# A change to a kernel

A Trainium2 kernel in Tile for eight cores. Each change is traced through the code before it is run; then its result is given, and at the end why.

## The inputs

From the reference program:

~~~python
kernel_name = 'mk_prb_d1_jaxref_r4_55c6e7'
~~~

The reference program's inputs, by name, type and shape, before any split over the cores:

~~~text
L0_attn_hidden_states: bfloat16 [4, 2048, 256]
L0_attn_Wq: bfloat16 [256, 256]
L0_attn_Wk: bfloat16 [256, 256]
L0_attn_Wv: bfloat16 [256, 256]
L0_attn_conv_q: bfloat16 [256, 4]
L0_attn_conv_k: bfloat16 [256, 4]
L0_attn_conv_v: bfloat16 [256, 4]
L0_attn_W_init: bfloat16 [1, 16, 16, 16]
L0_attn_ln_gamma: bfloat16 [16]
L0_attn_ln_beta: bfloat16 [16]
L0_attn_Wg: bfloat16 [256, 256]
L0_attn_Wo: bfloat16 [256, 256]
L0_ffn_Wr: bfloat16 [256, 16]
L0_ffn_br: bfloat16 [16]
L0_ffn_W1: bfloat16 [16, 256, 256]
L0_ffn_b1: bfloat16 [16, 256]
L0_ffn_g1: bfloat16 [16, 256]
L0_ffn_be1: bfloat16 [16, 256]
L0_ffn_W2: bfloat16 [16, 256, 256]
L0_ffn_b2: bfloat16 [16, 256]
~~~

## The kernel

This version passes the check below. Parts that the changes do not touch are left out, as marked.

~~~python
import numpy as np
import ml_dtypes
import concourse.bass as bass
import concourse.tile as tile
from concourse import mybir
BF = mybir.dt.bfloat16
F = mybir.dt.float32
F16 = mybir.dt.float16
U16 = mybir.dt.uint16
U32 = mybir.dt.uint32
I32 = mybir.dt.int32
ACT = mybir.ActivationFunctionType
ALU = mybir.AluOpType
AX = mybir.AxisListType
NT = 8
NTOK = 1024
E = 16
CAP = 192
HI = CAP // 16
NS = E * CAP
HS = CAP // 2
def input_shard_spec():
    return {}
def _consts():
    p = np.arange(128)
    ident = np.eye(128)
# ... lines 27 to 32 left out
    iota = np.tile(np.arange(16)[None, :], (128, 1))
    iotah = np.tile(np.arange(E * HI)[None, :], (128, 1))
# ... lines 35 to 43 left out
def kernel(tc, ins, outs):
    nc = tc.nc
    V, S, G, T, SY = nc.vector, nc.scalar, nc.gpsimd, nc.tensor, nc.sync
    g = lambda n: ins["L0_" + n]
    x_all = g("attn_hidden_states").rearrange("b l d -> (b l) d")
    pid = nc.partition_id()
# ... lines 50 to 61 left out
    ):
        def ps(name, tag, dt=F):
            n = 512 if dt == F else 1024
            return PS.tile([128, n], dt, name=name, tag=tag, bufs={"x": 4, "f": 3, "st": 1}[tag])
        xt = P.tile([128, NT, 256], BF, name="xt")
        xr = x_all.rearrange("(r t p) d -> p r t d", r=8, p=128)
        for i in range(4):
            SY.dma_start(out=xt[:, 2 * i:2 * i + 2], in_=xr[:, bass.ds(pid, 1), 2 * i:2 * i + 2, :].rearrange("p r t d -> p (r t) d"))
        xh = P.tile([3, 256], BF, name="xh")
        xr2 = x_all.rearrange("(r l) d -> r l d", r=8)
        SY.dma_start(out=xh[:], in_=xr2[bass.ds((pid + 7) % 8, 1), 1021:1024, :].rearrange("r l d -> (r l) d"))
        flag = P.tile([128, 1], F, name="flag")
        SY.dma_start(out=flag[:], in_=fl_d[bass.ds(pid, 1)].rearrange("r p o -> (r p) o"))
        w1m = P.tile([128, 4, 256], BF, name="w1m")
        SY.dma_start(out=w1m[:], in_=g("ffn_W1")[bass.ds(pid * 2, 2)].rearrange("e (k p) h -> p (e k) h", p=128))
        cbt = P.tile([128, cb.shape[1]], BF, name="cbt")
        S.dma_start(out=cbt[:], in_=cb_d[:])
        C = {}
# ... lines 80 to 83 left out
        cft = P.tile([128, cf.shape[1]], F, name="cft")
# ... lines 85 to 88 left out
        ident = C["ident"]
# ... lines 90 to 92 left out
        for n in "kvq":
            cvw[n] = P.tile([128, 2, 4], BF, name="cvw" + n)
        for n in ("k", "v", "q", "g", "o"):
            wnat[n] = P.tile([128, 2, 256], BF, name="wn_" + n)
        wr = P.tile([128, 2, 16], BF, name="wr")
        brb = P.tile([128, 16], BF, name="brb")
        S.dma_start(out=cvw["k"][:], in_=g("attn_conv_k").rearrange("(c p) j -> p c j", p=128))
        S.dma_start(out=wnat["k"][:], in_=g("attn_Wk").rearrange("(c p) i -> p c i", p=128))
        S.dma_start(out=wr[:], in_=g("ffn_Wr").rearrange("(c p) e -> p c e", p=128))
        S.dma_start(out=cft[:], in_=cf_d[:])
        SY.dma_start(out=brb[:], in_=g("ffn_br")[:].partition_broadcast(128))
        for n in ("v", "q"):
            SY.dma_start(out=wnat[n][:], in_=g("attn_W" + n).rearrange("(c p) i -> p c i", p=128))
            SY.dma_start(out=cvw[n][:], in_=g("attn_conv_" + n).rearrange("(c p) j -> p c j", p=128))
        b1r = P.tile([16, 256], BF, name="b1r")
        SY.dma_start(out=b1r[:], in_=g("ffn_b1")[:, :])
        gbr = P.tile([32, 256], BF, name="gbr")
        SY.dma_start(out=gbr[0:16, :], in_=g("ffn_g1")[:, :])
        SY.dma_start(out=gbr[16:32, :], in_=g("ffn_be1")[:, :])
        for n in ("g", "o"):
            SY.dma_start(out=wnat[n][:], in_=g("attn_W" + n).rearrange("(c p) i -> p c i", p=128))
        w0c = P.tile([128, 2, 16], BF, name="w0c")
        SY.dma_start(out=w0c[:], in_=g("attn_W_init").rearrange("o (c h) d v -> (o h d) c v", c=2))
        gb16 = P.tile([16, 2], BF, name="gb16")
        SY.dma_start(out=gb16[:, 0:1], in_=g("attn_ln_gamma").rearrange("(d o) -> d o", o=1))
        SY.dma_start(out=gb16[:, 1:2], in_=g("attn_ln_beta").rearrange("(d o) -> d o", o=1))
        b2r = P.tile([128, 256], BF, name="b2r")
        b1c = P.tile([128, 256], BF, name="b1c")
        id32 = P.tile([128, E * HI], F16, name="id32")
        G.memset(b2r[:], 0.0)
        G.memset(b1c[:], 0.0)
        G.memset(id32[:], 0.0)
        SY.dma_start(out=b2r[0:16, :], in_=g("ffn_b2")[:, :])
        w2 = P.tile([128, E, 2, 256], BF, name="w2")
        for e in range(0, E, 4):
            SY.dma_start(out=w2[:, e:e + 4], in_=g("ffn_W2")[e:e + 4].rearrange("e (k p) h -> p e k h", p=128))
        diag = {}
        for n in "kvq":
            cvf[n] = P.tile([128, 2, 4], F, name="cvf" + n)
            G.tensor_copy(cvf[n][:], cvw[n][:])
            G.tensor_scalar(cvf[n][:, :, 3], cvf[n][:, :, 3], 1.0, None, op0=ALU.add)
            diag[n] = P.tile([128, 2, 4, 128], BF, name="diag" + n)
            for c in range(2):
                for j in range(4):
                    G.tensor_scalar(diag[n][:, c, j], ident, cvf[n][:, c, j:j + 1], None, op0=ALU.mult)
        def rsqrt_ops(out, v, iters=2, tag="rs"):
            shp = list(v.shape)
            ti = W.tile(shp, I32, name="rs_i", tag=tag + "i", bufs=2)
            y = W.tile(shp, F, name="rs_y", tag=tag + "y", bufs=2)
            a = W.tile(shp, F, name="rs_a", tag=tag + "a", bufs=2)
# ... lines 143 to 150 left out
        def braid(*lists):
            n = max(len(l) for l in lists)
            for i in range(n):
                for l in lists:
                    if i < len(l):
                        l[i]()
        out_r = outs[0].rearrange("b l d -> (b l) d").rearrange("(r t p) d -> p r t d", r=8, p=128)
        ET = mybir.EngineType
        with tc.manual_schedule(engines={ET.PE, ET.Activation, ET.DVE}):
            st = P.tile([128, NT, 6], F, name="st")
            mv = P.tile([128, NT, 2], F, name="mv")
            ve = P.tile([128, NT], F, name="ve")
            rs = P.tile([128, NT], F, name="rs")
            xn = P.tile([128, NT, 256], BF, name="xn", tag="sq")
            xrT = P.tile([128, NT, 2, 128], BF, name="xrT", tag="xo")
            xnT = P.tile([128, 1032, 2], BF, name="xnT")
# ... lines 167 to 170 left out
            sth = P.tile([3, 6], F, name="sth")
            mvh = P.tile([3, 2], F, name="mvh")
            veh = P.tile([3, 1], F, name="veh")
            rsh = P.tile([3, 1], F, name="rsh")
            xnh = P.tile([3, 256], BF, name="xnh")
# ... lines 176 to 190 left out
            def wtrans(n):
                pt = ps("ptw", "x", BF)
                for a in range(2):
                    for b in range(2):
                        T.transpose(pt[:, a * 256 + b * 128:a * 256 + (b + 1) * 128], wnat[n][:, b, a * 128:(a + 1) * 128], ident)
                wT[n] = P.tile([128, 2, 256], BF, name="wT_" + n)
                S.activation(wT[n][:].rearrange("p a o -> p (a o)"), pt[:, 0:512], ACT.Copy)
# ... lines 198 to 224 left out
            for n in "kvq":
                act[n] = P.tile([128, 2, NTOK], BF, name=n + "T")
                pre[n] = P.tile([128, 2, 1028], BF, name="pre" + n, tag="pre", bufs=2)
            def proj_halo(n):
                ph = ps("ph", "x")
                for oc in range(2):
                    for ic in range(2):
                        T.matmul(ph[:, oc * 4:oc * 4 + 3], lhsT=wT[n][:, ic, oc * 128:(oc + 1) * 128], rhs=xnT[:, 0:3, ic], start=(ic == 0), stop=(ic == 1))
                S.activation(pre[n][:, :, 0:3], ph[:, 0:8].rearrange("p (c q) -> p c q", c=2)[:, :, 0:3], ACT.Copy)
            def proj(n, oc, hf):
                pp = ps("pp", "x")
                for ic in range(2):
                    T.matmul(pp[:], lhsT=wT[n][:, ic, oc * 128:(oc + 1) * 128], rhs=xnT[:, 3 + hf * 512:3 + (hf + 1) * 512, ic], start=(ic == 0), stop=(ic == 1))
                S.activation(pre[n][:, oc, 3 + hf * 512:3 + (hf + 1) * 512], pp[:], ACT.Copy)
            def conv(n, oc, hf):
                pc = ps("pc", "x")
                for j in range(4):
                    T.matmul(pc[:], lhsT=diag[n][:, oc, j], rhs=pre[n][:, oc, hf * 512 + j:hf * 512 + j + 512], start=(j == 0), stop=(j == 3))
                S.activation(act[n][:, oc, hf * 512:(hf + 1) * 512], pc[:], ACT.Silu)
# ... lines 244 to 247 left out
            wsum = P.tile([128, 16], F, name="wsum")
            V.tensor_copy(wsum[:], pl[:, 128:144])
            L = P.tile([128, NT, 16], F, name="L")
# ... lines 251 to 255 left out
            mx = P.tile([128, NT, 8], F, name="mx")
            mi = P.tile([128, NT, 8], U32, name="mi")
# ... lines 258 to 261 left out
            idxf = P.tile([128, 2, NT], F, name="idxf")
            V.tensor_copy(idxf[:].rearrange("p k t -> p t k"), mi[:, :, 0:2])
            ex = P.tile([128, NT, 16], F, name="ex")
            e2 = P.tile([128, NT], F, name="e2")
            V.tensor_tensor(ex[:], L[:], mx[:, :, 0:1].to_broadcast(b3), op=ALU.subtract)
            V.tensor_tensor(e2[:], mx[:, :, 1], mx[:, :, 0], op=ALU.subtract)
            oh = P.tile([128, 2 * NT, 16], BF, name="oh")
# ... lines 269 to 271 left out
            M = P.tile([128, NT, 16], BF, name="M")
            V.tensor_tensor(M[:], oh[:, 0:NT], oh[:, NT:2 * NT], op=ALU.add)
            S.activation(ex[:], ex[:], ACT.Exp)
            S.activation(e2[:], e2[:], ACT.Exp)
            pr = ps("pr", "f")
            T.matmul(pr[:, 0:128], lhsT=C["tri"], rhs=M[:].rearrange("p t e -> p (t e)"), start=True, stop=True)
            for i in range(NT - 1):
                T.matmul(pr[:, (i + 1) * 16:128].rearrange("p (t e) -> p t e", e=16), lhsT=C["ones"], rhs=M[:, i:i + 1, :].to_broadcast([128, NT - 1 - i, 16]), start=False, stop=True, skip_group_check=True)
            w1c = P.tile([128, 8, 4, 256], BF, name="w1c", tag="w1c")
            w1s = P.tile([128, 4], F, name="w1s")
            w1x = P.tile([128, 4, 256], BF, name="w1x")
            V.tensor_reduce(out=w1s[:], in_=w1m[:], op=ALU.add, axis=AX.X)
            b1s = P.tile([16, 1], F, name="b1s")
            V.tensor_reduce(out=b1s[:], in_=b1r[:], op=ALU.add, axis=AX.X)
            V.tensor_scalar(w1s[:], w1s[:], 1.0 / 256, None, op0=ALU.mult)
            rk4 = P.tile([128, 2, 128], F, name="rk4")
            V.tensor_tensor(rk4[:], oh[:].rearrange("p (k t) e -> p k (t e)", k=2), pr[:, 0:128].unsqueeze(1).to_broadcast([128, 2, 128]), op=ALU.mult)
            V.tensor_scalar(w1x[:, 0], w1m[:, 0], w1s[:, 0:1], None, op0=ALU.subtract)
            rank = P.tile([128, 16], F, name="rank")
            V.tensor_reduce(out=rank[:], in_=rk4[:].rearrange("p k (t e) -> p (k t) e", e=16), op=ALU.add, axis=AX.X)
            V.tensor_scalar(w1x[:, 1], w1m[:, 1], w1s[:, 1:2], None, op0=ALU.subtract)
            valid = P.tile([128, 16], F, name="valid")
            slot = P.tile([128, 16], F, name="slot")
            si = P.tile([128, 3, 16], I32, name="si")
# ... lines 296 to 301 left out
            sume = P.tile([128, NT], F, name="sume")
# ... lines 303 to 305 left out
            den = P.tile([128, NT], F, name="den")
            V.tensor_scalar(den[:], e2[:], 1.0, None, op0=ALU.add)
            V.tensor_scalar(sume[:], sume[:], 1e-9, None, op0=ALU.mult)
            lhf = P.tile([128, 2, 16], F, name="lhf")
            V.tensor_copy(lhf[:], si[:, 1:3])
            V.tensor_tensor(den[:], den[:], sume[:], op=ALU.max)
            wk = P.tile([128, 2, NT], F, name="wk")
            ohl = P.tile([128, 16, 16], BF, name="ohl")
            V.tensor_tensor(ohl[:], C["iota"].unsqueeze(1).to_broadcast(b4), lhf[:, 0].unsqueeze(2).to_broadcast(b4), op=ALU.is_equal)
            V.reciprocal(wk[:, 0], den[:])
            X = P.tile([128, 16, E * HI], BF, name="X", tag="xu")
            for kt in range(16):
                (G if kt % 4 == 3 else V).tensor_scalar(X[:, kt], C["iotah"], lhf[:, 1, kt:kt + 1], None, op0=ALU.is_equal)
                if kt == 1:
                    V.tensor_tensor(wk[:, 1], wk[:, 0], e2[:], op=ALU.mult)
            ohlt = P.tile([128, 16, 32], F16, name="ohlt")
            V.tensor_tensor(ohlt[:, :, 0:16].rearrange("p (k t) l -> p k t l", k=2), ohl[:].rearrange("p (k t) l -> p k t l", k=2), C["tokid"].unsqueeze(1).unsqueeze(3).to_broadcast([128, 2, NT, 16]), op=ALU.mult)
            V.tensor_tensor(ohlt[:, :, 16:32], ohl[:], wk[:].rearrange("p k t -> p (k t)").unsqueeze(2).to_broadcast(b4), op=ALU.mult)
            Y = P.tile([128, 16, 8], F, name="Y")
            V.tensor_tensor(Y[:], C["bm"].unsqueeze(1).to_broadcast([128, 16, 8]), slot[:].unsqueeze(2).to_broadcast([128, 16, 8]), op=ALU.mult)
            V.tensor_scalar(b1s[:], b1s[:], 1.0 / 256, None, op0=ALU.mult)
            V.tensor_scalar(b1c[0:16, :], b1r[:], b1s[:, 0:1], None, op0=ALU.subtract)
            with tc.collective(replica_groups=[list(range(8))], shared_outs=[w1c[:]], sems=1) as cc:
                cc.remote_dma_broadcast_einops(w1c[:].rearrange("p r a h -> p r (a h)"), w1x[:].rearrange("p a h -> p (a h)"), remote_sem=cc.sems[0], repeat="R p f -> S p R f")
                cc.wait_inc(cc.sems[0], 16, acquire=[w1c[:]])
            w1v = w1c[:].rearrange("p r (e k) h -> p (r e) k h", e=2)
            proj_halo("v")
            for q in quads:
# ... lines 334 to 336 left out
            sq["k"] = P.tile([128, 2, NTOK], BF, name="sqk", tag="sq", bufs=1)
# ... lines 338 to 345 left out
            sidx = P.tile([128, 130], U16, name="sidx")
# ... lines 347 to 353 left out
            idx = P.tile([128, E * HI], U16, name="idx")
# ... lines 355 to 358 left out
            xg = P.tile([128, NS, 2], BF, name="xg", tag="xy")
            xn32 = xnT[:].rearrange("p q c -> p (q c)").bitcast(U32)
            xg32 = xg[:].rearrange("p q c -> p (q c)").bitcast(U32)
            for gi in range(4):
                G.indirect_copy(xg32[:, gi * 768:(gi + 1) * 768], xn32[:, 3:3 + NTOK], idx[:, gi * 48:(gi + 1) * 48], True)
            pgt = ps("pgt", "f", BF)
            for c in range(2):
                T.transpose(pgt[:, c * 32:(c + 1) * 32], gbr[:, c * 128:(c + 1) * 128], ident[0:32, 0:32])
            gbt = P.tile([128, 2, 32], F, name="gbt")
            V.tensor_copy(gbt[:].rearrange("p c e -> p (c e)"), pgt[:, 0:64])
            ssq = {}
            def ssq_sum(n):
                psq = ps("psq", "f")
                for t in range(NT):
                    for c in range(2):
                        T.matmul(psq[:, t * 16 + c * 8:t * 16 + c * 8 + 8], lhsT=sq[n][:, c, t * 128:(t + 1) * 128], rhs=C["headsel"], start=True, stop=True)
                ssq[n] = P.tile([128, 128], F, name="ssq" + n)
                V.tensor_scalar(ssq[n][:], psq[:, 0:128], 1e-12, None, op0=ALU.add)
            ssq_sum("k")
            rk = P.tile([128, 128], F, name="rk")
# ... lines 379 to 381 left out
            w0s = P.tile([128, 2], F, name="w0s")
            w0f = P.tile([128, 2, 16], F, name="w0f")
            w0b = P.tile([128, 2, 128], BF, name="w0b")
# ... lines 385 to 389 left out
            wb = P.tile([128, E * HI, 16], BF, name="wb")
            def wbcast(lo):
                pw = ps("pw", "f")
                for j in range(2):
                    T.matmul(pw[:, j * 192:(j + 1) * 192], lhsT=ident[:, 16 + lo + j:17 + lo + j].to_broadcast([128, 128]), rhs=id32[:], start=True, stop=True)
                S.activation(wb[:, :, lo:lo + 2].rearrange("p h l -> p l h"), pw[:, 0:384].rearrange("p (l h) -> p l h", l=2), ACT.Copy)
            ktok = P.tile([128, NT, 256], BF, name="ktok")
            vtok = P.tile([128, NT, 256], BF, name="vtok")
# ... lines 398 to 413 left out
            um = P.tile([128, 256], BF, name="um")
            V.tensor_copy(um[:], pu[:, 0:256])
            uall = P.tile([128, 8, 256], BF, name="uall", tag="xu")
            with tc.collective(replica_groups=[list(range(8))], shared_outs=[uall[:]], sems=1) as cc:
                cc.remote_dma_broadcast_einops(uall[:], um[:], remote_sem=cc.sems[0], repeat="R p f -> S p R f")
                cc.wait_inc(cc.sems[0], 16, acquire=[uall[:]])
            sq["q"] = P.tile([128, 2, NTOK], BF, name="sqq", tag="sq", bufs=1)
            for c in range(2):
                G.tensor_tensor(sq["q"][:, c], act["q"][:, c], act["q"][:, c], op=ALU.mult)
            kT, qT = act["k"], act["q"]
            qp = P.tile([128, 2, 2, NTOK], BF, name="qp")
# ... lines 425 to 427 left out
            upar = P.tile([128, 256], BF, name="upar")
            sb0 = P.tile([128, 2, 128], BF, name="sb0")
            def get_sb0():
                V.tensor_scalar(upar[:], uall[:, bass.ds((pid // 2) * 2, 1), :].rearrange("p r f -> p (r f)"), flag[:, 0:1], None, op0=ALU.mult)
                V.tensor_tensor(sb0[:], upar[:].rearrange("p (c f) -> p c f", c=2), C["blk"].unsqueeze(1).to_broadcast([128, 2, 128]), op=ALU.mult)
                V.tensor_tensor(sb0[:], sb0[:], w0b[:], op=ALU.add)
            gbc = P.tile([128, 2], F, name="gbc")
            wog = P.tile([128, 2, 256], BF, name="wog")
            wob = P.tile([128, 2, 256], BF, name="wob")
            Mb = P.tile([128, 2, 256], BF, name="Mb")
            def late_weights():
                wtrans("g")
                wtrans("o")
                pgb = ps("pgb", "x")
                T.matmul(pgb[:, 0:2], lhsT=C["rep16"][0:16, :], rhs=gb16[:], start=True, stop=True)
                V.tensor_copy(gbc[:], pgb[:, 0:2])
                V.tensor_scalar(wog[:], wT["o"][:], gbc[:, 0:1], None, op0=ALU.mult)
                V.tensor_scalar(wob[:], wT["o"][:], gbc[:, 1:2], None, op0=ALU.mult)
            def late_m():
                pM = ps("pM", "x")
                for a in range(2):
                    for c in range(2):
                        T.matmul(pM[:, a * 256:(a + 1) * 256], lhsT=wnat["g"][:, c, a * 128:(a + 1) * 128], rhs=wob[:, c, :], start=(c == 0), stop=(c == 1))
                S.activation(Mb[:].rearrange("p a o -> p (a o)"), pM[:], ACT.Copy)
            yT = P.tile([128, NS + 8, 2], BF, name="yT")
            G.memset(yT[:, NS:NS + 8, :], 0.0)
            NP = E // 2
            hb, hsq, rr, rb, hn, gt, psv = {}, {}, {}, {}, {}, {}, {}
            def f_h(p):
                hb[p] = W.tile([128, 2, 2, CAP], BF, name="hb", bufs=4)
                hsq[p] = W.tile([128, 2, 2, CAP], BF, name="hsq", bufs=2)
                for j in range(2):
                    e = 2 * p + j
                    ph_ = ps("psh", "f")
                    for co in range(2):
                        dst = ph_[:, co * CAP:(co + 1) * CAP]
                        for k in range(2):
                            T.matmul(dst, lhsT=w1v[:, e, k, co * 128:(co + 1) * 128], rhs=xg[:, e * CAP:(e + 1) * CAP, k], start=(k == 0), stop=False)
                        T.matmul(dst, lhsT=b1c[:, co * 128:(co + 1) * 128], rhs=ident[:, e:e + 1].to_broadcast([128, CAP]), start=False, stop=True)
                    S.activation(hb[p][:, j].rearrange("p c s -> p (c s)"), ph_[:, 0:2 * CAP], ACT.Copy)
                    G.tensor_tensor(hsq[p][:, j], hb[p][:, j], hb[p][:, j], op=ALU.mult)
            def f_var(p):
                psv = ps("psv", "f")
                for j in range(2):
                    for s in range(2):
                        for co in range(2):
                            T.matmul(psv[0:HS, j * 2 + s:j * 2 + s + 1], lhsT=hsq[p][:, j, co, s * HS:(s + 1) * HS], rhs=C["inv"], start=(co == 0), stop=(co == 1))
                var = W.tile([HS, 4], F, name="var", bufs=2)
                rr[p] = W.tile([HS, 4], BF, name="rr", bufs=2)
                return [lambda: V.tensor_scalar(var[:], psv[0:HS, 0:4], 1e-5, None, op0=ALU.add)] + rsqrt_ops(rr[p][:], var[:], 2, tag="rsf")
            def f_rb(p):
                prr = ps("prr", "f")
                for j in range(4):
                    T.matmul(prr[:, j * HS:(j + 1) * HS], lhsT=rr[p][:, j:j + 1].to_broadcast([HS, 128]), rhs=ident[0:HS, 0:HS], start=True, stop=True)
                rb[p] = W.tile([128, 2, CAP], BF, name="rb", bufs=2)
                S.activation(rb[p][:].rearrange("p e s -> p (e s)"), prr[:, 0:2 * CAP], ACT.Copy)
            def f_hn(p):
                hn[p] = W.tile([128, 2, 2, CAP], BF, name="hn", bufs=3)
                V.tensor_tensor(hn[p][:], hb[p][:], rb[p][:].unsqueeze(2).to_broadcast([128, 2, 2, CAP]), op=ALU.mult)
                for j in range(2):
                    e = 2 * p + j
                    for co in range(2):
                        G.tensor_scalar(hn[p][:, j, co], hn[p][:, j, co], gbt[:, co, e:e + 1], gbt[:, co, 16 + e:17 + e], op0=ALU.mult, op1=ALU.add)
            def f_gelu(p):
                gt[p] = W.tile([128, 2, 2, CAP], BF, name="gt", bufs=2)
                S.activation(gt[p][:].rearrange("p e c s -> p (e c s)"), hn[p][:].rearrange("p e c s -> p (e c s)"), ACT.Gelu)
            def f_y(p, j):
                e = 2 * p + j
                py = ps("py", "f")
                for oc in range(2):
                    dst = py[:, oc * CAP:(oc + 1) * CAP]
                    for k in range(2):
                        T.matmul(dst, lhsT=w2[:, e, k, oc * 128:(oc + 1) * 128], rhs=gt[p][:, j, k, :], start=(k == 0), stop=False)
                    T.matmul(dst, lhsT=b2r[:, oc * 128:(oc + 1) * 128], rhs=ident[:, e:e + 1].to_broadcast([128, CAP]), start=False, stop=True)
                return lambda: V.tensor_tensor(yT[:, e * CAP:(e + 1) * CAP, :].rearrange("p s c -> p c s"), py[:, 0:2 * CAP].rearrange("p (c s) -> p c s", c=2), wb[:, e * HI:(e + 1) * HI, :].rearrange("p h l -> p (h l)").unsqueeze(1).to_broadcast([128, 2, CAP]), op=ALU.mult)
            pst = None
            osb = P.tile([128, NT, 256], BF, name="osb", tag="xo")
            osum = P.tile([128, NT, 16], F, name="osum")
            ro = P.tile([128, NT, 16], F, name="ro")
            zT = P.tile([128, NT, 2, 128], BF, name="zT")
            smk, snap, osq, z1 = {}, {}, {}, {}
            def a_s(u, half):
                if half == 0:
                    smk[u] = W.tile([128, 4, 2, 4, 64], BF, name="smk", bufs=2)
                pS = [ps("pS", "x") for _ in range(2)]
                for t2 in range(2):
                    for c in range(2):
                        for ab in range(2):
                            for i in range(2):
                                r = half * 2 + i
                                tok = (2 * u + t2) * 128 + ab * 64
                                col = t2 * 256 + c * 128
                                T.matmul(pS[i][ab * 64:(ab + 1) * 64, col:col + 128].rearrange("p (a q) -> p a q", a=2), lhsT=kT[32 * r:32 * r + 32, c, tok:tok + 64], rhs=qp[32 * r:32 * r + 32, c, :, tok:tok + 64], start=True, stop=True)
                return [lambda i=i: V.tensor_tensor(smk[u][:, half * 2 + i].rearrange("p t a q -> p (t a) q"), pS[i][:].rearrange("p (a q) -> p a q", a=8), C["cmask"].unsqueeze(1).to_broadcast([128, 8, 64]), op=ALU.mult) for i in range(2)]
            def a_snap(t, ab):
                def f():
                    snap[t, ab] = W.tile([128, 2, 128], BF, name="stb", bufs=5)
                    if not (t == 0 and ab == 0):
                        V.tensor_tensor(snap[t, ab][:], pst[:, 0:256].rearrange("p (c f) -> p c f", c=2), C["blk"].unsqueeze(1).to_broadcast([128, 2, 128]), op=ALU.mult)
                return f
            def a_state(t, ab):
                psl = slice(ab * 64, (ab + 1) * 64)
                for c in range(2):
                    T.matmul(pst[:, c * 128:(c + 1) * 128], lhsT=ktok[psl, t, c * 128:(c + 1) * 128], rhs=vtok[psl, t, c * 128:(c + 1) * 128], start=(t == 0 and ab == 0 and c == 0), stop=True, skip_group_check=True)
            def a_av(t):
                po = ps("po", "x")
                for c in range(2):
                    T.matmul(po[:, c * 128:(c + 1) * 128], lhsT=qT[:, c, t * 128:(t + 1) * 128], rhs=sb0[:, c], start=(c == 0), stop=True, skip_group_check=True)
                for ab in range(2):
                    if t == 0 and ab == 0:
                        continue
                    for c in range(2):
                        T.matmul(po[ab * 64:(ab + 1) * 64, c * 128:(c + 1) * 128], lhsT=qT[:, c, t * 128 + ab * 64:t * 128 + (ab + 1) * 64], rhs=snap[t, ab][:, c], start=False, stop=True, skip_group_check=True)
                for h in range(16):
                    c, r, par = h // 8, (h % 8) // 2, h % 2
                    for ab in range(2):
                        psl = slice(ab * 64, (ab + 1) * 64)
                        T.matmul(po[psl, h * 16:(h + 1) * 16], lhsT=smk[t // 2][psl, r, t % 2, c * 2 + par], rhs=vtok[psl, t, h * 16:(h + 1) * 16], start=False, stop=True, skip_group_check=True)
                S.activation(osb[:, t], po[:, 0:256], ACT.Copy)
                osq[t] = W.tile([128, 256], BF, name="osq", bufs=2)
                S.activation(osq[t][:], po[:, 0:256], ACT.Square, scale=0.25)
            def a_osum(t):
                return lambda: V.tensor_reduce(out=osum[:, t], in_=osq[t][:].rearrange("p (h d) -> p h d", h=16), op=ALU.add, axis=AX.X)
            def a_ro(u):
                sl = slice(2 * u, 2 * u + 2)
                return [lambda: V.tensor_tensor(osum[:, sl], osum[:, sl], ssq["q"][:, 2 * u * 16:(2 * u + 2) * 16].rearrange("p (t h) -> p t h", h=16), op=ALU.add)] + rsqrt_ops(ro[:, sl], osum[:, sl], 2, tag="rso")
            def a_z1(t):
                z1[t] = W.tile([128, 256], BF, name="z1", bufs=3)
                G.tensor_tensor(z1[t][:].rearrange("p (h d) -> p h d", h=16), osb[:, t].rearrange("p (h d) -> p h d", h=16), ro[:, t].unsqueeze(2).to_broadcast([128, 16, 16]), op=ALU.mult)
            def a_z(t):
                pg = ps("pg", "x")
                for c in range(2):
                    T.matmul(pg[:, 0:256], lhsT=xnT[:, 3 + t * 128:3 + (t + 1) * 128, c], rhs=wT["g"][:, c, :], start=(c == 0), stop=(c == 1))
                return lambda: V.tensor_tensor(z1[t][:], pg[:, 0:256], z1[t][:], op=ALU.mult)
            def a_zt(t):
                pz = ps("pz", "x", BF)
                for c in range(2):
                    T.transpose(pz[:, c * 128:(c + 1) * 128], z1[t][:, c * 128:(c + 1) * 128], ident)
                S.activation(zT[:, t].rearrange("p c q -> p (c q)"), pz[:, 0:256], ACT.Copy)
            chain = []
            chain2 = []
            for s in range(14):
                todo = []
                if 0 <= s - 8 < NT:
                    a_zt(s - 8)
                if 0 <= s - 3 < NT:
                    a_av(s - 3)
                p = s - 3
                if 0 <= p < NP:
                    f_gelu(p)
                p = s - 2
                if 0 <= p < NP:
                    f_rb(p)
                    todo.append(lambda p=p: f_hn(p))
                if s < NP:
                    f_h(s)
                u, half = divmod(s, 2)
                if u < 4:
                    todo += a_s(u, half)
                if s == 0:
                    pst = ps("pst", "st")
                if 0 <= s - 1 < NP:
                    chain += f_var(s - 1)
                if s == 1:
                    ssq_sum("q")
                    todo.append(lambda: V.tensor_scalar(ssq["q"][:], ssq["q"][:], 1e-5, None, op0=ALU.mult))
                    late_weights()
                if s == 2:
                    late_m()
                    todo.append(get_sb0)
                p = s - 3
                ys = []
                if 0 <= p < NP:
                    todo.append(f_y(p, 0))
                    todo.append(f_y(p, 1))
                t = s - 2
                if 0 <= t < NT:
                    todo.insert(1, a_snap(t, 0))
                    todo.insert(2, lambda t=t: a_state(t, 0))
                    todo.insert(4, a_snap(t, 1))
                    if t < NT - 1:
                        todo.insert(5, lambda t=t: a_state(t, 1))
                if 0 <= s - 4 < NT:
                    todo.append(a_osum(s - 4))
                if 0 <= s - 7 < NT:
                    a_z1(s - 7)
                    todo.append(a_z(s - 7))
                for f in todo:
                    f()
                    if chain:
                        chain.pop(0)()
                while chain:
                    chain.pop(0)()
                if s - 4 >= 0 and (s - 4) % 2 == 1 and (s - 4) // 2 < 4:
                    chain += a_ro((s - 4) // 2)
                    while chain:
                        chain.pop(0)()
            yg = P.tile([128, 2064, 2], BF, name="yg", tag="xy")
            y32 = yT[:].rearrange("p q c -> p (q c)").bitcast(U32)
            yg32 = yg[:].rearrange("p q c -> p (q c)").bitcast(U32)
            for a, n in ((0, 768), (768, 768), (1536, 528)):
                G.indirect_copy(yg32[:, a:a + n], y32, sidx[:, a // 16:(a + n) // 16], True)
            for s in range(14, 16):
                if s - 8 < NT:
                    a_zt(s - 8)
                if s - 7 < NT:
                    a_z1(s - 7)
                    a_z(s - 7)()
            oall4 = P.tile([128, 4, 8, 256], BF, name="oall4", tag="w1c")
            mine = [P.tile([128, 256], BF, name=f"mine{i}") for i in range(NT)]
            for t in range(NT):
                pf = ps("pf", "f")
                T.matmul(pf[:, 0:256], lhsT=ident, rhs=xt[:, t], start=True, stop=True, skip_group_check=True)
                for c in range(2):
                    T.matmul(pf[:, 0:256], lhsT=xnT[:, 3 + t * 128:3 + (t + 1) * 128, c], rhs=Mb[:, c], start=False, stop=True, skip_group_check=True)
# ... lines 643 to 649 left out
                with tc.collective(replica_groups=[list(range(8))], shared_outs=[dst], sems=1) as cc:
                    cc.remote_dma_broadcast_einops(dst, mine[t][:], remote_sem=cc.sems[0], repeat="R p f -> S p R f")
                    cc.wait_inc(cc.sems[0], 16, acquire=[dst])
                SY.dma_start(out=out_r[:, :, t, :], in_=dst)
~~~

## The check

Each version is built for the chip and then run in the instruction-level simulator with its race detector on. The run must end, and the outputs must be finite and agree with the reference within bounds. A version can fail by a data race, a semaphore race, a deadlock, NaN or inf, wrong values, a read of memory that it has not written, or a refusal by the build. The simulator fills memory that was never written with NaN and refuses most reads of bytes that still belong to an earlier tile. Tile gives a tile its slot at its first write; tiles of one tag take their slots in the order in which the code first writes them, while other ready work may be reordered; a deadlock over slots is found when the kernel is built. The race detector takes semaphore waits and drains, with what follows from them, as order. Queue order serves between TensorE's matmuls and transposes, except in the row-tile case below; on another engine it does not order a compute instruction's write after an earlier compute instruction's read, whatever the distance. It also counts as data races, when nothing orders them, two engines on one PSUM bank and 32-partition quadrant, reads included; two matmuls from different row tiles of one tiling mode into one bank and quadrant; and two Pool instructions in which different Q7 cores both read or both write the same 16 partitions, the cores being counted from each operand's start partition. A wait on an engine's compute instruction covers its earlier compute instructions. Most reads of SBUF or PSUM bytes last written under another tensor's name are refused, padding included.

## Change 1, to the kernel above

~~~diff
--- before.py
+++ after.py
@@ -72,8 +72,9 @@
         SY.dma_start(out=xh[:], in_=xr2[bass.ds((pid + 7) % 8, 1), 1021:1024, :].rearrange("r l d -> (r l) d"))
         flag = P.tile([128, 1], F, name="flag")
         SY.dma_start(out=flag[:], in_=fl_d[bass.ds(pid, 1)].rearrange("r p o -> (r p) o"))
-        w1m = P.tile([128, 4, 256], BF, name="w1m")
-        SY.dma_start(out=w1m[:], in_=g("ffn_W1")[bass.ds(pid * 2, 2)].rearrange("e (k p) h -> p (e k) h", p=128))
+        w1mx = P.tile([128, 2, 4, 256], BF, name="w1mx", tag="zz")
+        w1m = w1mx[:, 0]
+        SY.dma_start(out=w1m, in_=g("ffn_W1")[bass.ds(pid * 2, 2)].rearrange("e (k p) h -> p (e k) h", p=128))
         cbt = P.tile([128, cb.shape[1]], BF, name="cbt")
         S.dma_start(out=cbt[:], in_=cb_d[:])
         C = {}
@@ -106,9 +107,10 @@
             SY.dma_start(out=cvw[n][:], in_=g("attn_conv_" + n).rearrange("(c p) j -> p c j", p=128))
         b1r = P.tile([16, 256], BF, name="b1r")
         SY.dma_start(out=b1r[:], in_=g("ffn_b1")[:, :])
-        gbr = P.tile([32, 256], BF, name="gbr")
+        gbr = P.tile([48, 256], BF, name="gbr")
         SY.dma_start(out=gbr[0:16, :], in_=g("ffn_g1")[:, :])
         SY.dma_start(out=gbr[16:32, :], in_=g("ffn_be1")[:, :])
+        SY.dma_start(out=gbr[32:48, :], in_=g("ffn_b2")[:, :])
         for n in ("g", "o"):
             SY.dma_start(out=wnat[n][:], in_=g("attn_W" + n).rearrange("(c p) i -> p c i", p=128))
         w0c = P.tile([128, 2, 16], BF, name="w0c")
@@ -116,13 +118,10 @@
         gb16 = P.tile([16, 2], BF, name="gb16")
         SY.dma_start(out=gb16[:, 0:1], in_=g("attn_ln_gamma").rearrange("(d o) -> d o", o=1))
         SY.dma_start(out=gb16[:, 1:2], in_=g("attn_ln_beta").rearrange("(d o) -> d o", o=1))
-        b2r = P.tile([128, 256], BF, name="b2r")
         b1c = P.tile([128, 256], BF, name="b1c")
         id32 = P.tile([128, E * HI], F16, name="id32")
-        G.memset(b2r[:], 0.0)
         G.memset(b1c[:], 0.0)
         G.memset(id32[:], 0.0)
-        SY.dma_start(out=b2r[0:16, :], in_=g("ffn_b2")[:, :])
         w2 = P.tile([128, E, 2, 256], BF, name="w2")
         for e in range(0, E, 4):
             SY.dma_start(out=w2[:, e:e + 4], in_=g("ffn_W2")[e:e + 4].rearrange("e (k p) h -> p e k h", p=128))
@@ -279,8 +278,8 @@
                 T.matmul(pr[:, (i + 1) * 16:128].rearrange("p (t e) -> p t e", e=16), lhsT=C["ones"], rhs=M[:, i:i + 1, :].to_broadcast([128, NT - 1 - i, 16]), start=False, stop=True, skip_group_check=True)
             w1c = P.tile([128, 8, 4, 256], BF, name="w1c", tag="w1c")
             w1s = P.tile([128, 4], F, name="w1s")
-            w1x = P.tile([128, 4, 256], BF, name="w1x")
-            V.tensor_reduce(out=w1s[:], in_=w1m[:], op=ALU.add, axis=AX.X)
+            w1x = w1mx[:, 1]
+            V.tensor_reduce(out=w1s[:], in_=w1m, op=ALU.add, axis=AX.X)
             b1s = P.tile([16, 1], F, name="b1s")
             V.tensor_reduce(out=b1s[:], in_=b1r[:], op=ALU.add, axis=AX.X)
             V.tensor_scalar(w1s[:], w1s[:], 1.0 / 256, None, op0=ALU.mult)
@@ -313,20 +312,19 @@
             ohl = P.tile([128, 16, 16], BF, name="ohl")
             V.tensor_tensor(ohl[:], C["iota"].unsqueeze(1).to_broadcast(b4), lhf[:, 0].unsqueeze(2).to_broadcast(b4), op=ALU.is_equal)
             V.reciprocal(wk[:, 0], den[:])
+            ohlt = P.tile([128, 16, 32], F16, name="ohlt")
+            V.tensor_tensor(ohlt[:, :, 0:16].rearrange("p (k t) l -> p k t l", k=2), ohl[:].rearrange("p (k t) l -> p k t l", k=2), C["tokid"].unsqueeze(1).unsqueeze(3).to_broadcast([128, 2, NT, 16]), op=ALU.mult)
+            V.tensor_tensor(wk[:, 1], wk[:, 0], e2[:], op=ALU.mult)
+            V.tensor_tensor(ohlt[:, :, 16:32], ohl[:], wk[:].rearrange("p k t -> p (k t)").unsqueeze(2).to_broadcast(b4), op=ALU.mult)
             X = P.tile([128, 16, E * HI], BF, name="X", tag="xu")
             for kt in range(16):
-                (G if kt % 4 == 3 else V).tensor_scalar(X[:, kt], C["iotah"], lhf[:, 1, kt:kt + 1], None, op0=ALU.is_equal)
-                if kt == 1:
-                    V.tensor_tensor(wk[:, 1], wk[:, 0], e2[:], op=ALU.mult)
-            ohlt = P.tile([128, 16, 32], F16, name="ohlt")
-            V.tensor_tensor(ohlt[:, :, 0:16].rearrange("p (k t) l -> p k t l", k=2), ohl[:].rearrange("p (k t) l -> p k t l", k=2), C["tokid"].unsqueeze(1).unsqueeze(3).to_broadcast([128, 2, NT, 16]), op=ALU.mult)
-            V.tensor_tensor(ohlt[:, :, 16:32], ohl[:], wk[:].rearrange("p k t -> p (k t)").unsqueeze(2).to_broadcast(b4), op=ALU.mult)
+                V.tensor_scalar(X[:, kt], C["iotah"], lhf[:, 1, kt:kt + 1], None, op0=ALU.is_equal)
             Y = P.tile([128, 16, 8], F, name="Y")
             V.tensor_tensor(Y[:], C["bm"].unsqueeze(1).to_broadcast([128, 16, 8]), slot[:].unsqueeze(2).to_broadcast([128, 16, 8]), op=ALU.mult)
             V.tensor_scalar(b1s[:], b1s[:], 1.0 / 256, None, op0=ALU.mult)
             V.tensor_scalar(b1c[0:16, :], b1r[:], b1s[:, 0:1], None, op0=ALU.subtract)
             with tc.collective(replica_groups=[list(range(8))], shared_outs=[w1c[:]], sems=1) as cc:
-                cc.remote_dma_broadcast_einops(w1c[:].rearrange("p r a h -> p r (a h)"), w1x[:].rearrange("p a h -> p (a h)"), remote_sem=cc.sems[0], repeat="R p f -> S p R f")
+                cc.remote_dma_broadcast_einops(w1c[:].rearrange("p r a h -> p r (a h)"), w1x.rearrange("p a h -> p (a h)"), remote_sem=cc.sems[0], repeat="R p f -> S p R f")
                 cc.wait_inc(cc.sems[0], 16, acquire=[w1c[:]])
             w1v = w1c[:].rearrange("p r (e k) h -> p (r e) k h", e=2)
             proj_halo("v")
@@ -363,9 +361,10 @@
                 G.indirect_copy(xg32[:, gi * 768:(gi + 1) * 768], xn32[:, 3:3 + NTOK], idx[:, gi * 48:(gi + 1) * 48], True)
             pgt = ps("pgt", "f", BF)
             for c in range(2):
-                T.transpose(pgt[:, c * 32:(c + 1) * 32], gbr[:, c * 128:(c + 1) * 128], ident[0:32, 0:32])
-            gbt = P.tile([128, 2, 32], F, name="gbt")
-            V.tensor_copy(gbt[:].rearrange("p c e -> p (c e)"), pgt[:, 0:64])
+                T.transpose(pgt[:, c * 48:(c + 1) * 48], gbr[:, c * 128:(c + 1) * 128], ident[0:48, 0:48])
+            gbt = P.tile([128, 2, 48], F, name="gbt")
+            V.tensor_copy(gbt[:].rearrange("p c e -> p (c e)"), pgt[:, 0:96])
+            b2t = gbt[:, :, 32:48]
             ssq = {}
             def ssq_sum(n):
                 psq = ps("psq", "f")
@@ -453,19 +452,19 @@
             G.memset(yT[:, NS:NS + 8, :], 0.0)
             NP = E // 2
             hb, hsq, rr, rb, hn, gt, psv = {}, {}, {}, {}, {}, {}, {}
-            def f_h(p):
-                hb[p] = W.tile([128, 2, 2, CAP], BF, name="hb", bufs=4)
-                hsq[p] = W.tile([128, 2, 2, CAP], BF, name="hsq", bufs=2)
-                for j in range(2):
-                    e = 2 * p + j
-                    ph_ = ps("psh", "f")
-                    for co in range(2):
-                        dst = ph_[:, co * CAP:(co + 1) * CAP]
-                        for k in range(2):
-                            T.matmul(dst, lhsT=w1v[:, e, k, co * 128:(co + 1) * 128], rhs=xg[:, e * CAP:(e + 1) * CAP, k], start=(k == 0), stop=False)
-                        T.matmul(dst, lhsT=b1c[:, co * 128:(co + 1) * 128], rhs=ident[:, e:e + 1].to_broadcast([128, CAP]), start=False, stop=True)
-                    S.activation(hb[p][:, j].rearrange("p c s -> p (c s)"), ph_[:, 0:2 * CAP], ACT.Copy)
-                    G.tensor_tensor(hsq[p][:, j], hb[p][:, j], hb[p][:, j], op=ALU.mult)
+            def f_h(p, j):
+                if j == 0:
+                    hb[p] = W.tile([128, 2, 2, CAP], BF, name="hb", bufs=4)
+                    hsq[p] = W.tile([128, 2, 2, CAP], BF, name="hsq", bufs=2)
+                e = 2 * p + j
+                ph_ = ps("psh", "f")
+                for co in range(2):
+                    dst = ph_[:, co * CAP:(co + 1) * CAP]
+                    for k in range(2):
+                        T.matmul(dst, lhsT=w1v[:, e, k, co * 128:(co + 1) * 128], rhs=xg[:, e * CAP:(e + 1) * CAP, k], start=(k == 0), stop=False)
+                    T.matmul(dst, lhsT=b1c[:, co * 128:(co + 1) * 128], rhs=ident[:, e:e + 1].to_broadcast([128, CAP]), start=False, stop=True)
+                S.activation(hb[p][:, j].rearrange("p c s -> p (c s)"), ph_[:, 0:2 * CAP], ACT.Copy)
+                G.tensor_tensor(hsq[p][:, j], hb[p][:, j], hb[p][:, j], op=ALU.mult)
             def f_var(p):
                 psv = ps("psv", "f")
                 for j in range(2):
@@ -495,20 +494,18 @@
                 e = 2 * p + j
                 py = ps("py", "f")
                 for oc in range(2):
-                    dst = py[:, oc * CAP:(oc + 1) * CAP]
                     for k in range(2):
-                        T.matmul(dst, lhsT=w2[:, e, k, oc * 128:(oc + 1) * 128], rhs=gt[p][:, j, k, :], start=(k == 0), stop=False)
-                    T.matmul(dst, lhsT=b2r[:, oc * 128:(oc + 1) * 128], rhs=ident[:, e:e + 1].to_broadcast([128, CAP]), start=False, stop=True)
-                return lambda: V.tensor_tensor(yT[:, e * CAP:(e + 1) * CAP, :].rearrange("p s c -> p c s"), py[:, 0:2 * CAP].rearrange("p (c s) -> p c s", c=2), wb[:, e * HI:(e + 1) * HI, :].rearrange("p h l -> p (h l)").unsqueeze(1).to_broadcast([128, 2, CAP]), op=ALU.mult)
+                        T.matmul(py[:, oc * CAP:(oc + 1) * CAP], lhsT=w2[:, e, k, oc * 128:(oc + 1) * 128], rhs=gt[p][:, j, k, :], start=(k == 0), stop=(k == 1))
+                return [lambda oc=oc: V.scalar_tensor_tensor(yT[:, e * CAP:(e + 1) * CAP, oc], in0=py[:, oc * CAP:(oc + 1) * CAP], scalar=b2t[:, oc, e:e + 1], in1=wb[:, e * HI:(e + 1) * HI, :].rearrange("p h l -> p (h l)"), op0=ALU.add, op1=ALU.mult) for oc in range(2)]
             pst = None
             osb = P.tile([128, NT, 256], BF, name="osb", tag="xo")
             osum = P.tile([128, NT, 16], F, name="osum")
             ro = P.tile([128, NT, 16], F, name="ro")
-            zT = P.tile([128, NT, 2, 128], BF, name="zT")
+            zT = P.tile([128, NT, 2, 128], BF, name="zT", tag="zz")
             smk, snap, osq, z1 = {}, {}, {}, {}
             def a_s(u, half):
                 if half == 0:
-                    smk[u] = W.tile([128, 4, 2, 4, 64], BF, name="smk", bufs=2)
+                    smk[u] = W.tile([128, 4, 2, 4, 64], BF, name="smk", bufs=3)
                 pS = [ps("pS", "x") for _ in range(2)]
                 for t2 in range(2):
                     for c in range(2):
@@ -529,15 +526,20 @@
                 psl = slice(ab * 64, (ab + 1) * 64)
                 for c in range(2):
                     T.matmul(pst[:, c * 128:(c + 1) * 128], lhsT=ktok[psl, t, c * 128:(c + 1) * 128], rhs=vtok[psl, t, c * 128:(c + 1) * 128], start=(t == 0 and ab == 0 and c == 0), stop=True, skip_group_check=True)
-            def a_av(t):
-                po = ps("po", "x")
-                for c in range(2):
-                    T.matmul(po[:, c * 128:(c + 1) * 128], lhsT=qT[:, c, t * 128:(t + 1) * 128], rhs=sb0[:, c], start=(c == 0), stop=True, skip_group_check=True)
-                for ab in range(2):
-                    if t == 0 and ab == 0:
-                        continue
-                    for c in range(2):
-                        T.matmul(po[ab * 64:(ab + 1) * 64, c * 128:(c + 1) * 128], lhsT=qT[:, c, t * 128 + ab * 64:t * 128 + (ab + 1) * 64], rhs=snap[t, ab][:, c], start=False, stop=True, skip_group_check=True)
+            po_ = {}
+            def a_av(t, part):
+                if part == 0:
+                    po_[t] = ps("po", "x")
+                    po = po_[t]
+                    for c in range(2):
+                        T.matmul(po[:, c * 128:(c + 1) * 128], lhsT=qT[:, c, t * 128:(t + 1) * 128], rhs=sb0[:, c], start=(c == 0), stop=True, skip_group_check=True)
+                    for ab in range(2):
+                        if t == 0 and ab == 0:
+                            continue
+                        for c in range(2):
+                            T.matmul(po[ab * 64:(ab + 1) * 64, c * 128:(c + 1) * 128], lhsT=qT[:, c, t * 128 + ab * 64:t * 128 + (ab + 1) * 64], rhs=snap[t, ab][:, c], start=False, stop=True, skip_group_check=True)
+                    return
+                po = po_[t]
                 for h in range(16):
                     c, r, par = h // 8, (h % 8) // 2, h % 2
                     for ab in range(2):
@@ -565,69 +567,77 @@
                     T.transpose(pz[:, c * 128:(c + 1) * 128], z1[t][:, c * 128:(c + 1) * 128], ident)
                 S.activation(zT[:, t].rearrange("p c q -> p (c q)"), pz[:, 0:256], ACT.Copy)
             chain = []
-            chain2 = []
-            for s in range(14):
-                todo = []
-                if 0 <= s - 8 < NT:
-                    a_zt(s - 8)
-                if 0 <= s - 3 < NT:
-                    a_av(s - 3)
-                p = s - 3
-                if 0 <= p < NP:
-                    f_gelu(p)
-                p = s - 2
-                if 0 <= p < NP:
-                    f_rb(p)
-                    todo.append(lambda p=p: f_hn(p))
-                if s < NP:
-                    f_h(s)
+            def pop(n=1):
+                for _ in range(n):
+                    if chain:
+                        chain.pop(0)()
+            def run(fs):
+                for f in fs:
+                    f()
+                    pop()
+            NSLOT = 14
+            for s in range(NSLOT):
+                ok = lambda i, n=NT: 0 <= i < n
+                if ok(s - 3):
+                    f_gelu(s - 3)
+                if ok(s - 2):
+                    f_rb(s - 2)
+                if ok(s):
+                    f_h(s, 0)
                 u, half = divmod(s, 2)
-                if u < 4:
-                    todo += a_s(u, half)
+                sm_ = a_s(u, half) if u < 4 else []
                 if s == 0:
                     pst = ps("pst", "st")
-                if 0 <= s - 1 < NP:
+                if ok(s - 2):
+                    f_hn(s - 2)
+                if ok(s - 2):
+                    a_snap(s - 2, 0)()
+                y0 = f_y(s - 3, 0) if ok(s - 3) else []
+                if ok(s - 2):
+                    a_state(s - 2, 0)
+                run(sm_[0:1])
+                if ok(s - 1):
                     chain += f_var(s - 1)
+                run(y0)
+                if ok(s):
+                    f_h(s, 1)
+                if ok(s - 2):
+                    a_snap(s - 2, 1)()
+                    pop()
+                if ok(s - 3):
+                    a_av(s - 3, 0)
+                run(sm_[1:2])
+                if ok(s - 2) and s - 2 < NT - 1:
+                    a_state(s - 2, 1)
+                y1 = f_y(s - 3, 1) if ok(s - 3) else []
                 if s == 1:
                     ssq_sum("q")
-                    todo.append(lambda: V.tensor_scalar(ssq["q"][:], ssq["q"][:], 1e-5, None, op0=ALU.mult))
+                    V.tensor_scalar(ssq["q"][:], ssq["q"][:], 1e-5, None, op0=ALU.mult)
                     late_weights()
                 if s == 2:
                     late_m()
-                    todo.append(get_sb0)
-                p = s - 3
-                ys = []
-                if 0 <= p < NP:
-                    todo.append(f_y(p, 0))
-                    todo.append(f_y(p, 1))
-                t = s - 2
-                if 0 <= t < NT:
-                    todo.insert(1, a_snap(t, 0))
-                    todo.insert(2, lambda t=t: a_state(t, 0))
-                    todo.insert(4, a_snap(t, 1))
-                    if t < NT - 1:
-                        todo.insert(5, lambda t=t: a_state(t, 1))
-                if 0 <= s - 4 < NT:
-                    todo.append(a_osum(s - 4))
-                if 0 <= s - 7 < NT:
+                    get_sb0()
+                run(y1)
+                if ok(s - 8):
+                    a_zt(s - 8)
+                if ok(s - 7):
                     a_z1(s - 7)
-                    todo.append(a_z(s - 7))
-                for f in todo:
-                    f()
-                    if chain:
-                        chain.pop(0)()
-                while chain:
-                    chain.pop(0)()
-                if s - 4 >= 0 and (s - 4) % 2 == 1 and (s - 4) // 2 < 4:
+                    a_z(s - 7)()
+                    pop()
+                if ok(s - 3):
+                    a_av(s - 3, 1)
+                pop(20)
+                if ok(s - 4):
+                    a_osum(s - 4)()
+                if ok(s - 4) and (s - 4) % 2 == 1:
                     chain += a_ro((s - 4) // 2)
-                    while chain:
-                        chain.pop(0)()
+            pop(20)
             yg = P.tile([128, 2064, 2], BF, name="yg", tag="xy")
             y32 = yT[:].rearrange("p q c -> p (q c)").bitcast(U32)
             yg32 = yg[:].rearrange("p q c -> p (q c)").bitcast(U32)
             for a, n in ((0, 768), (768, 768), (1536, 528)):
                 G.indirect_copy(yg32[:, a:a + n], y32, sidx[:, a // 16:(a + n) // 16], True)
-            for s in range(14, 16):
+            for s in range(NSLOT, 16):
                 if s - 8 < NT:
                     a_zt(s - 8)
                 if s - 7 < NT:
~~~

### Trace

1. The hunks in the diff's order:
   - `w1m` becomes view 0 of `w1mx` (tag "zz").
   - `gbr` grows to 48 rows, with a DMA of ffn_b2 into rows 32:48.
   - `b2r`, its memset and its DMA go.
   - `w1x` becomes view 1 of `w1mx`.
   - `ohlt` and `wk[:, 1]` move ahead of `X`, and all 16 `X` writes go to VectorE.
   - The broadcast source is the `w1x` view.
   - `pgt` and `gbt` widen from 32 to 48 columns, and `b2t` is added.
   - `f_h` is split by j.
   - `f_y` drops the bias matmul and returns two `scalar_tensor_tensor` lambdas.
   - `zT` takes tag "zz", and `smk` goes to bufs=3.
   - `a_av` is split in two parts.
   - The slot loop is rewritten, and `a_ro` is left in `chain` across slots.

2. Views of `w1mx`. The DMA writes `w1m` as [128,4,256], and `w1mx[:, 0]` has that shape. `w1x[:, 0]` and `w1x[:, 1]` are written from `w1m` in printed lines. The writes of rows 2 and 3 lie in left-out lines that also name `w1x` and `w1m`, and such names still resolve. The halves do not overlap in bytes.

3. Does `zT` overwrite the broadcast source too early? `w1mx` is 2·4·256·2 = 4096 bytes, and `zT` is 8·2·128·2 = 4096. The first write of `zT` is `a_zt(0)` at s=8, on ScalarE. Tile's release of `w1mx` depends on all its accessors, the remote DMA's read of `w1x` included. By s=8 the chain has also passed through `f_h`, which reads `w1c` after `wait_inc(cc.sems[0], 16, acquire=[w1c[:]])`. That wait alone covers arrivals here, not the sends; the tile release is what orders the source. All `w1mx` accesses come earlier in the code than `zT`, so no slot cycle forms.

4. Bias b2. `T.transpose(pgt[:, c*48:(c+1)*48], gbr[:, c*128:...], ident[0:48, 0:48])` writes 48 bf16 columns at byte 0 and byte 96. Both are 4-byte aligned and the count is even, so the pair rule in the Trainium skill's PSUM page puts each element at its own address. Rows 0:16, 16:32 and 32:48 of `gbr` each have a DMA. The copy takes 96 columns into [128,2,48]. Gamma stays at e and beta at 16+e, while `b2t[:, oc, e]` is b2[e, oc·128+p]. The output partition of `py` for oc is feature oc·128+p, so the scalar is the right one.

5. The new `scalar_tensor_tensor`: in0 is fp32 PSUM [128,192], the scalar is an fp32 [128,1] in SBUF, and in1 is bf16 SBUF [128,192]. One tensor input comes from PSUM, which VectorE permits, and all start at partition 0. It gives (py + b2)·wb, the old value. `py` and `e` are locals of one call, and `oc=oc` binds. Each oc group opens with start at k=0 and closes at k=1. The second start clears bits, but the finished data of oc=0 stays.

6. `ohlt` and `X`. `wk[:, 0]` is written by `reciprocal` and `wk[:, 1]` just before the second `ohlt` half reads both. The first half reads `ohl` and `tokid`, both ready. `X` on VectorE takes the same operands, and Tile supplies the waits.

7. PSUM tag "f", three slots, at s=6. The order is prr(4), psh(6,0), py(3,0), psv(5), psh(6,1), py(3,1), then prr(5). psv follows prr, whose ScalarE copy is already emitted. psh(6,1) follows psh(6,0), whose copy is emitted too. py(3,1) follows py(3,0), read by `run(y0)` earlier. Could psv remain unread when prr(5) wants its slot, because `a_ro(0)` stands ahead in `chain` from s=5? `pop(20)` at the slot's end comes before prr(5), and seven single pops precede it: sm_ one, y0 two, snap one, sm_ one, y1 two. That drains 27 entries. `rsqrt_ops` is partly left out, but its gap is eight lines for 2 iterations, so two such lists plus two heads fitting in 27 is plausible, not shown. At s=1 the sequence is psh, psv, psh, psq; psq takes the first psh's slot, and prr(0) at s=2 takes psv's, read by then.

8. PSUM tag "x", four slots. `po` now stays open from `a_av(t,0)` to `a_av(t,1)`. At s=7 the tiles are pS, pS, po(4), pg(0), exactly four. At s=8 they are po(5), pz(0), pg(1); po(5) replaces a pS that was read at s=7. At s=3, pS, pS and po(0) fit. At s=1, pS, pS, ptw, ptw, pgb: the fifth replaces pS0, read by `run(sm_[0:1])`. No cycle appears.

9. Accumulation in `po`. Part 0 clears the bank with c=0, and part 1 adds with start=False into the same bank. No other tile gets that bank between them. Part 1's row tile for ab=0 writes partitions 0–63 and that for ab=1 writes 64–127, so the two row tiles use different quadrants.

10. `smk`. Tile u is written at s=2u and 2u+1 and last read by `a_av(2u+1,1)` at s=2u+4. Tile u+2 is written at s=2u+4 before that read is emitted; bufs=3 gives it a free slot, and u+3 comes at s=2u+6. `osq[t]` is read at s=t+4 after `osq[t+1]` is written; two slots suffice. `snap`: by `a_av(t,0)` at s=t+3, both `snap[t+1]` tiles have been written, so four of five live.

11. State order. In slot s: snap(t,0), state(t,0), snap(t,1), state(t,1) with t=s-2. Every state write has a VectorE read of `pst` between it and the next, so row tiles 0–63 and 64–127 on `pst` are separated by waits. snap(0,0) is unwritten, but `a_av` skips it.

12. `ro` before `a_z1`. `a_ro(0)` enters at the end of s=5 after osum(0) and osum(1), and is drained in s=6; z1(0) reads at s=7. `a_ro(3)` enters at s=11 and drains at s=12; z1(6) reads at s=13 and z1(7) at s=14. `rr[p]` is computed in slot p+1 and read in slot p+2. `get_sb0` at s=2 precedes `a_av(0,0)` at s=3.

13. Space. `smk` adds 4096 and `gbt` 128; sharing "zz" saves 4096 and `b2r` 512, so usage falls.

14. Forecast: a pass. The riskiest access is `zT` over the broadcast source, closed by the release of `w1mx`, which depends on the remote DMA's read. The remaining doubt is how that send is accounted for, and the length of `rsqrt_ops`.

Verdict before the run: it passes the check (chance of passing: 80 in 100).

### Result

The version passed the check.

## Why change 1 passed

A near version deadlocked:

~~~text
concourse.bass_interp.DeadlockException: Deadlock detected!
Tile oall4_2159 (needed by I-2179, InstRemoteDMABroadcastHostgenTriggerAnt from kernel.py::659) is waiting for a slot of tag 'w1c' of pool 'sb' (bufs=1); all of that tag's slots are held by w1c_431.
Tile smk_1232 (needed by I-1266, InstTensorTensor from kernel.py::517) is waiting for a slot of tag 'smk' (without tag= or offset=, a tile's tag is its name) of pool 'wk' (bufs=2); all of that tag's slots are held by smk_846, smk_997.
If the tiles on a line above must be live at the same time, raise bufs= for their tag or give some of them another tag.
[cut]
~~~

From that version to this one (the hunks that bear on the fault; 3 others are left out):

~~~diff
--- before.py
+++ after.py
@@ -501,9 +502,9 @@
             osum = P.tile([128, NT, 16], F, name="osum")
             ro = P.tile([128, NT, 16], F, name="ro")
-            zT = P.tile([128, NT, 2, 128], BF, name="zT")
+            zT = P.tile([128, NT, 2, 128], BF, name="zT", tag="zz")
             smk, snap, osq, z1 = {}, {}, {}, {}
             def a_s(u, half):
                 if half == 0:
-                    smk[u] = W.tile([128, 4, 2, 4, 64], BF, name="smk", bufs=2)
+                    smk[u] = W.tile([128, 4, 2, 4, 64], BF, name="smk", bufs=3)
                 pS = [ps("pS", "x") for _ in range(2)]
                 for t2 in range(2):
~~~

The weakest place is `smk`. Splitting `a_av` puts `a_av(s - 3, 1)`, which reads `smk[t // 2]`, at the slot's end, after `run(sm_[0:1])`. At s=4 that run first writes `smk[2]`, while `a_av(1, 1)`, the last reader of `smk[0]`, comes later. Three tiles are then live, and `bufs=3` gives each a slot.

With `bufs=2` the near version stopped in the build: `smk_1232`, needed by I-1266, an InstTensorTensor, waits while `smk_846` and `smk_997` hold both slots. These are likely `smk[2]`, `smk[0]` and `smk[1]`. PE and DVE lie under `tc.manual_schedule`, so they keep code order. VectorE stops at the `smk[2]` write. `a_state(2, 1)` must wait for the `pst` read in `a_snap(2, 1)`, which is behind that write, and `a_av(1, 1)` is behind `a_state(2, 1)` on TensorE. The circle closes.

The `oall4` line, with `w1c_431` holding the slot, is likely a consequence: later readers of `w1c` never get placed.

Before change 1, two slots sufficed because `a_av(s - 3)` stood ahead of the `todo` entries that write `smk`. The rule, that a tile gets its slot at its first write and a slot cycle fails the build, comes from the stated check and the message.

On a chip. No chip run of this version is shown, and a pass in the simulator leaves that open.

The trace in hindsight. The forecast was right. Step 10 decided it: last read at s=2u+4, `smk[u+2]` first written earlier in that slot, three slots needed. The recounts hold: seven single pops before `pop(20)` at s=6, exactly four "x" tiles at s=7, 4096 bytes for `smk`. Step 14 ranked `zT` over the broadcast source as riskiest, but the run points to `smk`. Step 7 rested on the partly left-out `rsqrt_ops`, and step 2 on left-out writes of `w1x`. The pass settles, for the simulator, both the chain's length and the reuse of the broadcast source by `zT`.

To carry over. When a consumer is moved to the end of a software-pipelined slot under a manual schedule, recount the live tiles of each tag it reads at the slot where the next tile is first written, and compare with `bufs`.
